# A change to a kernel

A Trainium2 kernel in raw Bass. Each change is traced through the code before it is run; then its result is given, and at the end why.

## The inputs

The reference program's inputs, by name, type and shape:

~~~text
x: float32 [8, 256, 128]
cond_8: float32 [8, 8]
L0_cond_W_base: float32 [128, 128]
L0_cond_b_base: float32 [128]
L0_cond_As: float32 [8, 16, 128]
L0_cond_Bs: float32 [8, 128, 16]
L0_ffn_ln1_w: float32 [128]
L0_ffn_ln1_b: float32 [128]
L0_ffn_ln2_w: float32 [128]
L0_ffn_ln2_b: float32 [128]
L0_ffn_smha_sim: float32 [128, 8]
L0_ffn_smha_gates: float32 [8]
L0_ffn_q_proj: float32 [8, 128, 128]
L0_ffn_k_proj: float32 [8, 128, 128]
L0_ffn_v_proj: float32 [8, 128, 128]
L0_ffn_o_proj: float32 [8, 128, 128]
L0_ffn_moe_sim: float32 [128, 8]
L0_ffn_moe_gates: float32 [8]
L0_ffn_w1: float32 [8, 128, 128]
L0_ffn_w2: float32 [8, 128, 128]
L1_cond_W_up: float32 [8, 256, 128]
L1_cond_b_up: float32 [8, 256]
L1_cond_W_gate: float32 [8, 256, 128]
L1_cond_b_gate: float32 [8, 256]
L1_cond_W_down: float32 [8, 128, 256]
L1_cond_b_down: float32 [8, 128]
L1_ffn_wg: float32 [128, 16]
L1_ffn_bg: float32 [16]
L1_ffn_w1: float32 [16, 128, 32]
L1_ffn_b1: float32 [16, 32]
L1_ffn_w2: float32 [16, 32, 128]
L1_ffn_b2: float32 [16, 128]
L1_ffn_gamma: float32 [128]
L1_ffn_beta: float32 [128]
L2_cond_skill_gate: float32 [8, 128, 512]
L2_cond_skill_up: float32 [8, 128, 512]
L2_cond_skill_down: float32 [8, 512, 128]
L2_cond_shared_gate: float32 [128, 512]
L2_cond_shared_up: float32 [128, 512]
L2_cond_shared_down: float32 [512, 128]
L2_ffn_phi_w: float32 [2048, 128]
L2_ffn_phi_b: float32 [2048]
L2_ffn_expert_w: float32 [64, 128, 128]
L2_ffn_expert_b: float32 [64, 128]
L3_cond_weight: float32 [8, 128, 128]
L3_cond_mask: float32 [128, 128]
L3_cond_bias: float32 [128]
L3_ffn_Wq: float32 [128, 128]
L3_ffn_Wk_c: float32 [128, 32]
L3_ffn_Wv_c: float32 [128, 32]
L3_ffn_Wk: float32 [32, 128]
L3_ffn_Wv: float32 [32, 128]
L3_ffn_Wo: float32 [128, 128]
L3_ffn_W_shared_in: float32 [128, 512]
L3_ffn_W_shared_out: float32 [256, 128]
L3_ffn_W1_shared: float32 [128, 512]
L3_ffn_W2_experts: float32 [8, 256, 128]
L3_ffn_Wg_gate: float32 [128, 2]
L3_ffn_We_gate: float32 [128, 8]
L3_ffn_group_bias: float32 [2]
L3_ffn_expert_bias: float32 [8]
L3_ffn_norm1_w: float32 [128]
L3_ffn_norm2_w: float32 [128]
~~~

## The kernel

This version passes the check below. Parts that the changes do not touch are left out, as marked.

~~~python
import numpy as np
import concourse.bass as bass
from concourse import mybir
from contextlib import ExitStack
F32 = mybir.dt.float32
BF16 = mybir.dt.bfloat16
U32 = mybir.dt.uint32
I32 = mybir.dt.int32
ALU = mybir.AluOpType
ACT = mybir.ActivationFunctionType
X = mybir.AxisListType.X
P = 128
T = 256
K = 2
NB = 8
U = 2
NI = NB // U
E = 8
EPS = 1e-5
RMS_EPS = 1e-6
NEG = -1e30
HEADS, DH = 16, 8
AVM = 64 + 8
STACK = 9 * DH
DC = 32
HALF = 1024
NSLOT = 64
PSLOT = 32
ST = 16
HEADW = 4 * P + NB + 4 + 4 * 8 + 2 * 16
SCALE0 = float(1.0 / np.sqrt(np.float32(P)))
SCALE3 = float(1.0 / np.sqrt(np.float32(DH)))
CONSTS = {}
def _constants():
    cols = []
    def put(name, a):
        a = np.asarray(a, np.float32)
        full = np.zeros((P, a.shape[1]), np.float32)
        full[:a.shape[0]] = a
        at = sum(c.shape[1] for c in cols)
        CONSTS[name] = (at, at + a.shape[1], a.shape[0])
        cols.append(full)
    k = np.arange(P)
    put("ident", np.eye(P))
    put("ones", np.ones((P, P)))
    put("causal", np.concatenate([np.where(k[None] <= k[:, None], 0, NEG), np.zeros((P, P)),
                                  np.where(k[None] <= k[:, None], 0, NEG)], 1))
    put("selR", (k[:, None] % 32 == 2 * (k[:, None] // 32) + np.arange(2 * P)[None] // P))
    put("samep", (k[:, None] % PSLOT == k[None] % PSLOT))
    pair = np.arange(0, DH, 2, dtype=np.float32) / np.float32(DH)
    inv = (np.float32(1.0) / np.float32(10000.0) ** pair).astype(np.float32)
    ang = np.arange(T, dtype=np.float32)[:, None] * inv[None]
    d = k % DH
    put("cos", np.cos(ang)[:, d // 2].T)
    put("sin", np.sin(ang)[:, d // 2].T * np.where(d % 2 == 0, -1, 1)[:, None])
    put("headg", (k[:, None] % 32 // DH == np.arange(4)[None]))
    c8 = np.arange(8 * P)[None]
    put("selM", (k[:, None] % 32 == 16 * (c8 // (4 * P)) + 4 * (c8 % (4 * P) // P) + c8 % P // 32))
    put("selD", (np.arange(64)[:, None] % 32 == np.arange(HALF)[None] // PSLOT))
    put("selP", (np.arange(64)[:, None] % PSLOT == k[None] % PSLOT))
    put("selG", ((k[:, None] % 32 < 8) & (k[:, None] % 4 == np.arange(4 * P)[None] // P)))
    put("ones3", np.ones((3, P)))
    put("later", np.tril(np.ones((3, 2)), -1))
    return np.concatenate(cols, 1)
_CONST_ARRAY = _constants()
NF32 = CONSTS["selM"][0]
NBF = CONSTS["ones3"][1] - NF32
ORDER_A = {
    "SP": """
# ... lines 70 to 79 left out
    UG0.5 SPR0.7 O1.6 UG1.5 QK.7 DN.5 NT1.6 SC.7 L1G.5 LOG1.6 VT.7 PT.7 MH0.6 AT.7 MH1.6 GTR1.6 SPR1.6 O1.7
    MOE.6 NT1.7 UG0.6 LOG1.7 MH0.7 UG1.6 MH1.7 GTR1.7 DN.6 SPR1.7 L1G.6 MOE.7 UG0.7 UG1.7 DN.7 L1G.7""",
    "ACT": """
    AF0.0 GX0.0 RX.0 GTR0.0 RW0.0 RW1.0 AF0.1 CV.0 QKC.0 EX.0 GX0.1 VC.0 PTC.0 GTR0.1 RW0.1 RW1.1 QKC.1 VC.1 AF1.0 AF0.2
    EX.1 PTC.1 GX1.0 GU0.0 GU1.0 GTR1.0 GX0.2 GTR0.2 AF1.1 SI0.0 RW0.2 RW1.2 SI1.0 GU0.1 AF0.3 GX1.1 GU1.1 DN.0
    QKC.2 GTR1.1 LX.0 GX0.3 EX.2 VC.2 PTC.2 GTR0.3 RW0.3 RW1.3 SI0.1 QKC.3 SI1.1 AF1.2 DN.1 EX.3 LX.1 AF0.4
    GX1.2 GU0.2 VC.3 PTC.3 GTR1.2 GU1.2 GX0.4 GTR0.4 AF1.3 SI0.2 RW0.4 RW1.4 SI1.2 GU0.3 DN.2 GU1.3 GX1.3 AF0.5
# ... lines 87 to 106 left out
ORDER_BD = {
# ... lines 108 to 209 left out
class Signals:
    def __init__(self, sem):
# ... lines 212 to 214 left out
        self.consts_loaded = sem("consts_loaded")
        self.spread_loaded = sem("spread_loaded")
        self.qk_loaded = sem("qk_loaded")
        self.cond_diff = sem("cond_diff")
        self.consts_bf = sem("consts_bf")
# ... lines 220 to 251 left out
        self.gate_ready = sem("gate_ready")
        self.gate_T = sem("gate_T")
        self.gateT_ready = sem("gateT_ready")
# ... lines 255 to 271 left out
        self.route_T = sem("route_T")
        self.mask_ready = sem("mask_ready")
        self.b_loaded = sem("b_loaded")
        self.phib_ready = sem("phib_ready")
        self.parts_stored = sem("parts_stored")
        self.parts_loaded = sem("parts_loaded")
        self.yr_ready = sem("yr_ready")
# ... lines 279 to 298 left out
        self.lg_mm = sem("lg_mm")
# ... lines 300 to 302 left out
        self.mdT_ready = sem("mdT_ready")
# ... lines 304 to 366 left out
def build(nc, A, out):
    with ExitStack() as ctx:
        def sb(name, shape, dt=F32):
            return ctx.enter_context(nc.sbuf_tensor(name, shape, dt))
        def per_stream(name, shape, dt=F32):
            return [sb(f"{name}{u}", shape, dt) for u in range(U)]
        PS = [ctx.enter_context(nc.psum_tensor(f"ps{u}", [P, 4, 512], F32)) for u in range(U)]
        PF = [PS[u][:, :, :].rearrange("p b c -> p (b c)") for u in range(U)]
        cst = sb("cst", [P, NF32])
        cbf = sb("cbf", [P, NBF], BF16)
        cpart = sb("cpart", [P, 2])
        condc = sb("condc", [P, NB, E])
        def con(name):
            a, b, rows = CONSTS[name]
            if a >= NF32:
                return cbf[0:rows, a - NF32:b - NF32]
            return cst[0:rows, a:b]
        ident, identb = con("ident"), sb("identb", [P, P], BF16)
        ones = con("ones")
        cos, sin = con("cos"), con("sin")
        arena_words = 35382
        arena = sb("arena", [P, arena_words])
        def region(first=0):
            at = [first]
            def take(shape, dt=F32):
                n = int(np.prod(shape[1:]))
                words = n if dt != BF16 else (n + 1) // 2
                v = arena[0:shape[0], at[0]:at[0] + words]
                at[0] += words
                assert at[0] <= arena_words, at[0]
                if dt != F32:
                    v = v.bitcast(dt)
                if len(shape) == 3:
                    v = v.rearrange("p (a b) -> p a b", a=shape[1])
                if len(shape) == 4:
                    v = v.rearrange("p (a b c) -> p a b c", a=shape[1], b=shape[2])
                return v
            return take
# ... lines 405 to 425 left out
        ta = region(NB * P + 2 * HALF + 8 * P + 4 + 2 * P + 2 + 12 * P)
# ... lines 427 to 429 left out
        def in_head(n):
            head_at[0] += n
            return head[:, head_at[0] - n:head_at[0]]
# ... lines 433 to 442 left out
        EXPW = 3 * T + 5
        wexp = [ta([P, EXPW]) for _ in range(U)]
        hsT = [yT[0][:, :, :], yT[1][:, :, :], ta([P, K, P])]
        def gate_pairs(shape):
            return [[ta(shape) for _ in range(U)] for _ in range(2)]
        nhT = [nT, [xC[u][:, :].rearrange("p (k d) -> p k d", k=K) for u in range(U)]]
        nrm, nsq = [nC, x1C], [sqC, y1C]
        gate_words = ta([P, NB * P])
        gate4 = [[gate_words[:, (2 * g + u) * T:(2 * g + u + 1) * T].rearrange("p (k c r) -> p k c r", k=K, c=4) for u in range(U)]
                 for g in range(2)]
        gateR = [ta([P, T]) for _ in range(2)]
        selR = con("selR").rearrange("k (h p) -> k h p", h=2)
        lnst, lnmv, lnva, lnrs = (gate_pairs(w) for w in ([P, K, 6], [P, K, 2], [P, K], [P, K]))
        gl_, gd, gs_, gm_ = (gate_pairs([P, K, E]) for _ in range(4))
        gss, grn, glow, gtop = (gate_pairs([P, K]) for _ in range(4))
# ... lines 458 to 462 left out
        cbf_f32 = both8m[:, 0:NBF]
# ... lines 464 to 472 left out
        tb = region()
        w3y = tb([P, NB, P])
        phiC = tb([P, 2 * HALF])
        l1w1, l1w2 = tb([P, 4, P]), tb([P, 4, P])
        l1b1 = tb([P, 4])
        l1b2 = tb([P, 2, P])
        l1g = tb([P, 2])
        shw = tb([P, 12, P])
        phib3 = tb([3, 2 * HALF], BF16)
        HID_AT = NB * P + 2 * HALF + 8 * P + 4 + 2 * P + 2 + 12 * P + HALF
        hid = [tb([P, 4, T]) for _ in range(NB)]
        skw = [tb([P, 2, 12, P]) for _ in range(U)]
# ... lines 485 to 489 left out
        phib_d = nc.dram_tensor("phib_scratch", (3, 2 * HALF), BF16).ap()
        nmd = tb([P, 16])
        nmd3 = [tb([P, P], BF16) for _ in range(2)]
        mdT = [tb([64, P], BF16) for _ in range(2)]
        dsum = tb([P, 32])
        nmc = tb([P, K, 4, 32])
        mcn = tb([P, K, 32])
# ... lines 497 to 499 left out
        rden = tb([P, K, 16])
        den_hi, den_lo, q_hi, q_lo, prod, rem = (H3[1][:, a, :].rearrange("p (k b e) -> p k b e", k=K, b=NB)
                                                 for a in range(6))
        rR, rRb = tb([P, T]), tb([P, T], BF16)
        rm8 = tb([P, 8])
        eD = [tb([P, K, HALF]) for _ in range(U)]
        td = region()
        csF = td([P, NB * P])
        td([P, 2 * HALF])
        ytl = td([P, ST, P])
# ... lines 510 to 535 left out
        EBB_AT = HID_AT + 10 * 2048 + 2048 + 2048 + 8 * P + 2 * P + 11 * ST + P
# ... lines 537 to 560 left out
        s = Signals(lambda name: ctx.enter_context(nc.semaphore(name)))
        out_stored = [s.out_stored0, s.out_stored1]
        second = [s.second0, s.second1]
        def at(b, n=1, k=0):
            return n * b + k + 1
        def loaded(b, dmas):
            return 16 * NI + 16 * dmas * (b // 2 + 1)
        def walk(order, step):
            for word in order.split():
                name, b = word.split(".")
                step(name, int(b))
        def nth(engine, steps, word):
            words = ORDER_A[engine].split()
            return sum(w.split(".")[0] in steps.split() for w in words[:words.index(word) + 1])
        w0_loads = [(w0[n], "L0_" + k) for n, k in (("q", "q_proj"), ("k", "k_proj"), ("v", "v_proj"), ("o", "o_proj"),
                                                    ("w1", "w1"), ("w2", "w2"))]
        FIRST = CONSTS["causal"][0]
        SPREAD = CONSTS["samep"][0]
        b_loads = [(l1w1, "l1w1"), (l1w2, "l1w2"), (l1b1, "l1b1"), (l1b2, "l1b2"), (l1g, "l1g"), (shw, "shared"),
                   (phiC, "phiC"), (phib, "phib"), (w3raw[:, :, :], "w3"), (mask3[:, :], "mask3")]
        c_loads = [(ebb, "expert_b")]
        d_loads = [(b3c, "bias3"), (wq, "Wq"), (wqs, "Wqs"), (wk, "Wk"),
# ... lines 583 to 587 left out
        def _(sp):
            sp.dma_start(head, A["head"]).then_inc(s.setup_loaded, 16)
            sp.dma_start(cst[:, 0:FIRST], A["consts_f"][:, 0:FIRST]).then_inc(s.setup_loaded, 16)
            for dst, src in w0_loads[:2]:
                sp.dma_start(dst, A[src]).then_inc(s.qk_loaded, 16)
            for dst in (cond, condc):
                sp.dma_start(dst[:, :, :], A["cond_bc"]).then_inc(s.spread_loaded, 16)
            sp.dma_start(cst[:, FIRST:SPREAD], A["consts_f"][:, FIRST:SPREAD]).then_inc(s.spread_loaded, 16)
            sp.dma_start(cbf_f32, A["consts_b"]).then_inc(s.consts_loaded, 16)
            sp.dma_start(cpart[:, :], A["consts_p"]).then_inc(s.consts_loaded, 16)
            for dst, src in w0_loads[2:]:
                sp.dma_start(dst, A[src]).then_inc(s.w0_loaded, 16)
            sp.dma_start(cst[:, SPREAD:], A["consts_f"][:, SPREAD:]).then_inc(s.b_loaded, 16)
            for dst, n in b_loads:
                sp.dma_start(dst, A[n]).then_inc(s.b_loaded, 16)
            sp.wait_ge(s.route_cond_ready, 1)
            def step_a(n, b):
                u = b % 2
                if n == "LE":
                    e = sp.value_load(idx[0:1, b, 0:1], min_val=0, max_val=E - 1)
                    if b >= 2:
                        sp.wait_ge(s.y1_ready, at(b - 2))
                    sp.dma_start(wexp[u], A["l1_experts"][e]).then_inc(second[u], 16)
            walk(ORDER_A["SP"], step_a)
            sp.wait_ge(s.a_done, 1)
            def step_b(n, b):
                u = b % 2
                if n == "LOAD":
                    chosen = [sp.value_load(idx[0:1, b, m:m + 1], min_val=0, max_val=E - 1) for m in range(2)]
                    if b >= 2:
                        sp.wait_ge(s.uC_mm, at(b - 2))
                    for m in range(2):
                        sp.dma_start(skw[u][:, m], A["skills"][chosen[m]]).then_inc(second[u], 16)
                if n in ("EWA", "EWB"):
                    h = ("EWA", "EWB").index(n)
                    sp.wait_ge(s.z_mm, at(4 * h + 3))
                    sp.dma_start(ew_c[h], A["expert_w"][h]).then_inc(s.ew_loaded, 16)
                if n == "EBD":
                    sp.wait_ge(s.xt_added, 4 * NB)
                    sp.wait_ge(s.mcT_ready, NB)
                    sp.wait_ge(s.selp_loaded, 16)
                    for dst, n in c_loads:
                        sp.dma_start(dst, A[n]).then_inc(s.c_loaded, 16)
                    for dst, n in d_loads:
                        sp.dma_start(dst, A[n]).then_inc(s.d_loaded, 16)
            def step_d(n, b):
                u = b % 2
                if n == "ST":
                    sp.wait_ge(s.out_ready, at(b))
                    sp.dma_start(out[b], xC[u][:, :]).then_inc(out_stored[u], 16)
            def step_bd(n, b):
                step_b(n, b)
                step_d(n, b)
            walk(ORDER_BD["SP"], step_bd)
            for u in range(2):
                sp.wait_ge(out_stored[u], 16 * NI)
            sp.sem_inc(s.stores_left, 1)
        @block.tensor
        def _(pe):
# ... lines 647 to 655 left out
            def step_a(n, b):
# ... lines 657 to 672 left out
                for g in range(2):
# ... lines 674 to 679 left out
                    if n == f"LOG{g}":
                        if b == 0:
                            pe.wait_ge(s.weff_ready, 2)
                        pe.wait_ge(s.nC_ready, nth("ACT", "AF0 AF1", f"AF{g}.{b}"))
                        for k in range(K):
                            mm(bank[:, k * 16:k * 16 + E], nrm[g][u][:, k * P:(k + 1) * P], sims[g], start=True, stop=True)
                        pe.wait_ge(s.sq_ready, nth("ACT", "AF0 AF1", f"AF{g}.{b}"))
                        for k in range(K):
                            last = mm(bank[:, k * 16 + E:k * 16 + E + 1], nsq[g][u][:, k * P:(k + 1) * P], ones[:, 0:1],
                                      start=True, stop=True)
                        last.then_inc(s.logit_mm, 1)
                    if n == f"GTR{g}":
                        pe.wait_ge(s.gate_ready, nth("DVE", "GE0 GE1", f"GE{g}.{b}"))
                        for k in range(K):
                            last = tr(bank[:, T + k * P:T + (k + 1) * P], gate4[g][u][:, k].rearrange("p c r -> p (c r)"), ident)
                        last.then_inc(s.gate_T, 1)
                    if n == f"SPR{g}":
                        pe.wait_ge(s.gateT_ready, nth("ACT", "GTR0 GTR1", f"GTR{g}.{b}"))
                        if g == 0 and b == 0:
                            pe.wait_ge(s.spread_loaded, 16 * 3)
                            pe.wait_ge(s.weff_ready, 3)
                        if g == 0 and b >= 2:
                            pe.wait_ge(s.hid_scaled, at(b - 2, 2, 1))
# ... lines 703 to 708 left out
                        last.then_inc(s.gate_bc, 1)
                if n == "QK":
                    if b == 0:
                        pe.wait_ge(s.qk_loaded, 32)
                    else:
                        pe.wait_ge(s.attn_scaled, at(b - 1, 2, 1))
                    for j, w in enumerate(("q", "k")):
# ... lines 716 to 799 left out
                    last.then_inc(s.l1_logit_mm, 1)
            walk(ORDER_A["PE"], step_a)
            pe.wait_ge(s.b_loaded, all_b)
            pe.wait_ge(s.consts_bf, 1)
            pe.wait_ge(s.a_done, 1)
            for b in range(NB):
                if b == 3:
# ... lines 807 to 814 left out
                        last = mm(PS[1][:, (2 * b + h) % 4, j * T:(j + 1) * T], l1w1[:, 2 * h + j, :], uR[:, b, :],
                                  start=True, stop=True)
                    last.then_inc(s.l1_hid_mm, 1)
            selM = con("selM").rearrange("k (a j p) -> k a j p", a=2, j=4)
            selD = con("selD")
            low, high = PS[0], PS[1]
            def step_b(n, b):
                u = b % 2
                pair = slice(32 * (b // 2), 32 * (b // 2) + 32)
                for h in range(2):
                    if n == f"BC{h}":
                        if h == 0:
                            if b == 0:
                                pe.wait_ge(s.mask_ready, 1)
                            else:
                                pe.wait_ge(s.zn_aff, at(b - 1))
                        else:
                            pe.wait_ge(s.l1_hid_ready, at(b, 2, 0))
                        for j in range(2):
                            last = mm(low[:, 1, j * T:(j + 1) * T], selM[pair, b % 2, 2 * h + j, :], rRb[pair, :], start=True, stop=True)
                        last.then_inc(s.l1_bc_mm, 1)
                if n == "Z":
                    pe.wait_ge(s.l1_hid_ready, at(b, 2, 1))
                    if b > 0:
                        pe.wait_ge(s.zn_ready, at(b - 1))
                    for k in range(K):
                        o = low[:, 0, k * P:(k + 1) * P]
                        for j in range(4):
                            mm(o, hid[b][:, j, k * P:(k + 1) * P], l1w2[:, j, :], start=j == 0, stop=False)
                        mm(o, rR[pair, k * P:(k + 1) * P], l1b2[pair, b % 2, :], start=False, stop=False)
                        last = mm(o, uR[:, b, k * P:(k + 1) * P], ident, start=False, stop=True)
                    last.then_inc(s.z_mm, 1)
                if n == "ZT":
# ... lines 848 to 886 left out
                for st_ in range(8):
                    h, k, c = st_ // 4, st_ // 2 % 2, st_ % 2
                    if n == f"LG{st_}":
                        if st_ < 2:
                            pe.wait_ge(s.uC_ready, at(b))
                            if b == 0:
                                pe.wait_ge(s.parts_loaded, 16)
                            else:
                                pe.wait_ge(s.eD_ready, at(b - 1, 8, 6 + c))
                        else:
                            pe.wait_ge(s.eD_ready, at(b, 8, st_ - 2))
                        col = h * HALF + c * 512
                        mm(high[:, c, :], uR[:, b, k * P:(k + 1) * P], phiC[:, col:col + 512], start=True, stop=False)
                        mm(high[:, c, :], con("ones3"), phib3[:, col:col + 512], start=False, stop=True).then_inc(s.lg_mm, 1)
                    if n == f"MT{st_}":
                        pe.wait_ge(s.md_ready, at(b, 8, st_))
                        if st_ > 0:
                            pe.wait_ge(s.mdT_ready, at(b, 8, st_ - 1))
                        elif b > 0:
                            pe.wait_ge(s.mcT_ready, at(b - 1))
                        tr(high[:, 3, P + 64 * c:P + 64 * (c + 1)].bitcast(BF16), nmd3[c], identb[:, :]).then_inc(s.md_T, 1)
                    if n == f"SH{st_}":
                        pe.wait_ge(s.mdT_ready, at(b, 8, st_))
                        pe.wait_ge(s.lg_read, at(b, 8, st_))
                        mm(high[:, c, :], mdT[c], selD[:, 0:512], start=False, stop=True,
# ... lines 912 to 1140 left out
            def step_bd(n, b):
                step_b(n, b)
                step_d(n, b)
            walk(ORDER_BD["PE"], step_bd)
        @block.scalar
        def _(act):
# ... lines 1147 to 1156 left out
            def step_a(n, b):
                u = b % 2
                for g in range(2):
# ... lines 1160 to 1172 left out
                    if n == f"GX{g}":
                        act.wait_ge(s.gdiff, nth("DVE", "GB0 GB1", f"GB{g}.{b}"))
                        av(gd[g][u], gd[g][u], ACT.Exp).then_inc(s.gexp, 1)
                    if n == f"GTR{g}":
                        act.wait_ge(s.gate_T, nth("PE", "GTR0 GTR1", f"GTR{g}.{b}"))
                        if b > 0:
                            act.wait_ge(s.gate_bc, nth("PE", "SPR0 SPR1", f"SPR{g}.{b - 1}"))
                        av(gateR[g], bank[:, T:2 * T], ACT.Copy).then_inc(s.gateT_ready, 1)
                for h in range(2):
                    if n == f"RW{h}":
                        act.wait_ge(s.gate_bc, nth("PE", "SPR0 SPR1", f"SPR0.{b}"))
                        if b >= 2:
                            act.wait_ge(s.attn_scaled, at(b - 2, 2, 1))
                        av(rwB[u][:, 4 * h:4 * h + 4, :].rearrange("p e t -> p (e t)"),
                           wide[:, 2 * h:2 * h + 2, :].rearrange("p c t -> p (c t)"), ACT.Copy).then_inc(s.gateB_ready, 1)
                    if n == f"GU{h}":
                        act.wait_ge(s.moe_hid, at(b, 2, h))
# ... lines 1190 to 1194 left out
                    act.wait_ge(s.cond_diff, 1)
                    av(cond[:, :, :], cond[:, :, :], ACT.Exp)
                    av(wsel[:, :, :], wsel[:, :, :], ACT.Exp).then_inc(s.sig_exp, 1)
                if n == "CV":
                    act.wait_ge(s.consts_loaded, 32)
                    av(cbf[:, :], cbf_f32, ACT.Copy)
                    av(identb[:, :], ident, ACT.Copy).then_inc(s.consts_bf, 1)
                if n == "QKC":
                    act.wait_ge(s.qk_mm, at(b))
                    if b >= 2:
                        act.wait_ge(s.score_mm, at(b - 2))
                    av(qkC[u].rearrange("p a t -> p (a t)"), mid, ACT.Copy).then_inc(s.qk_ready, 1)
                if n == "VC":
                    act.wait_ge(s.v_mm, at(b))
                    if b >= 2:
                        act.wait_ge(s.attn_mm, at(b - 2))
                    av(vT[u].rearrange("p k d -> p (k d)"), tail[:, 0:T], ACT.Copy).then_inc(s.v_ready, 1)
                if n == "EX":
                    act.wait_ge(s.mx_ready, at(b))
# ... lines 1214 to 1216 left out
                if n == "PTC":
                    act.wait_ge(s.prob_T, at(b))
                    if b >= 2:
                        act.wait_ge(s.attn_mm, at(b - 2))
                    av(attT[u], mid[:, 0:3 * P], ACT.Copy).then_inc(s.probT_ready, 1)
                for j in range(2):
                    if n == f"SI{j}":
# ... lines 1224 to 1243 left out
            def step_b(n, b):
                u = b % 2
                if n == "ZT":
                    act.wait_ge(s.zn_T, at(b))
                    if b >= 2:
                        act.wait_ge(s.x2_ready, at(b - 2))
                    av(sqC[u][:, :], low[:, 1, 0:T], ACT.Identity, scale=l1g[:, 0:1],
                       bias=l1g[:, 1:2]).then_inc(s.zn_aff, 1)
                for q in range(6):
                    if n == f"SG{q}":
                        act.wait_ge(s.sk_gate, at(b, 6, q))
                        if q == 0 and b >= 2:
                            act.wait_ge(s.uC_mm, at(b - 2))
                        av(H3[u][:, 2 * q:2 * q + 2, :].rearrange("p a t -> p (a t)"), low[:, 2, :],
                           ACT.Gelu_apprx_tanh).then_inc(s.sk_gelu, 1)
                if n == "UC":
                    act.wait_ge(s.uC_mm, at(b))
                    av(uR[:, b, :], low[:, 2, 0:T], ACT.Copy).then_inc(s.uC_ready, 1)
                if n == "UT":
                    act.wait_ge(s.uC_T, at(b))
                    if b >= 2:
                        act.wait_ge(s.xt_mm, at(b - 2, 4, 3))
                    av(uT[u].rearrange("p k d -> p (k d)"), low[:, 3, 0:T], ACT.Copy).then_inc(s.uT_ready, 1)
                for st_ in range(8):
                    h, k, c = st_ // 4, st_ // 2 % 2, st_ % 2
                    if n == f"MT{st_}":
                        act.wait_ge(s.md_T, at(b, 8, st_))
                        av(mdT[c], high[0:64, 3, P + 64 * c:P + 64 * (c + 1)].bitcast(BF16), ACT.Copy).then_inc(s.mdT_ready, 1)
                    if n == f"SH{st_}":
                        act.wait_ge(s.lg_shift, at(b, 8, st_))
                        if k == 0 and c == 0 and b > 0:
                            act.wait_ge(s.xt_mm, at(b - 1, 4, 2 * h + 1))
                        av(eD[h][:, k, c * 512:(c + 1) * 512], high[:, c, :], ACT.Exp).then_inc(s.eD_ready, 1)
                if n == "MC":
                    act.wait_ge(s.mc_T, at(b))
                    av(mcR[0:64, b, :], high[0:64, 3, 0:P].bitcast(BF16), ACT.Copy).then_inc(s.mcT_ready, 1)
                for h in range(2):
                    if n == f"JT{h}":
                        act.wait_ge(s.yn_ready, h + 1)
                        act.wait_ge(s.uC_mm, NB)
                        for t in range(8 * h, 8 * h + 8):
                            last = av(xn[:, t, :], xacc[:, t, :], ACT.Tanh, scale=rstd16[:, t:t + 1], bias=nb16[:, t:t + 1])
                        last.then_inc(s.xn_ready, 1)
                    if n == f"JN{h}":
                        act.wait_ge(s.xn_T, h + 1)
                        av(xnC[:, h * 1024:(h + 1) * 1024], PF[0][:, 1024:2048], ACT.Copy).then_inc(s.xn_copied, 1)
            low, scores = PS[0], PS[1]
            def step_d(n, b):
# ... lines 1292 to 1358 left out
            def step_bd(n, b):
                step_b(n, b)
                step_d(n, b)
            walk(ORDER_BD["ACT"], step_bd)
        @block.vector
        def _(dve):
            V = nc.vector
# ... lines 1366 to 1401 left out
            def step_a(n, b):
# ... lines 1403 to 1442 left out
                for g in range(2):
# ... lines 1444 to 1478 left out
                    if n == f"GB{g}":
# ... lines 1480 to 1491 left out
                        V.scalar_tensor_tensor(D, L, 0.0, top0.unsqueeze(2).to_broadcast(full), ALU.max,
                                               ALU.subtract).then_inc(s.gdiff, 1)
                        for k in range(K):
                            V.match_replace(S[:, k, :], m8[:, k, :], L[:, k, :], 9.0)
                        dr()
                        V.tensor_tensor(L, L, low0.unsqueeze(2).to_broadcast(full), ALU.is_gt)
                        dr()
                        V.scalar_tensor_tensor(S, S, 0.0, L, ALU.is_gt, ALU.mult)
                    if n == f"GE{g}":
                        D, S, den1 = gd[g][u], gs_[g][u], glow[g][u]
                        dr()
                        dve.wait_ge(s.gexp, nth("ACT", "GX0 GX1", f"GX{g}.{b}"))
                        if b >= 2:
                            dve.wait_ge(s.gate_T, nth("PE", "GTR0 GTR1", f"GTR{g}.{b - 2}"))
                        V.tensor_tensor(D, D, S, ALU.mult)
                        dr()
                        V.reduce_sum(den1, D, X)
                        dr()
                        V.reciprocal(den1, den1)
                        dr()
                        four = [P, K, 4, E]
                        V.tensor_tensor(gate4[g][u][:, :, :, 0:E], D.unsqueeze(2).to_broadcast(four),
                                        den1.unsqueeze(2).unsqueeze(3).to_broadcast(four), ALU.mult).then_inc(s.gate_ready, 1)
                for h in range(2):
                    half = slice(4 * h, 4 * h + 4)
                    if n == f"S8A{h}":
# ... lines 1518 to 1532 left out
                if n == "MXA":
                    dve.wait_ge(s.score_mm, at(b))
                    if b == 0:
                        dve.wait_ge(s.spread_loaded, 48)
                    if b >= 2:
                        dve.wait_ge(s.prob_T, at(b - 2))
# ... lines 1539 to 1615 left out
                dr()
            V.tensor_scalar(rR, rR, 0.0, None, ALU.is_lt)
            dr()
            V.tensor_copy(rRb, rR)
            dr().then_inc(s.mask_ready, 1)
            low, high = PS[0], PS[1]
            def step_b(n, b):
                u = b % 2
# ... lines 1624 to 1859 left out
            def step_bd(n, b):
                step_b(n, b)
                step_d(n, b)
            walk(ORDER_BD["DVE"], step_bd)
        @block.gpsimd
        def _(pool):
            G = nc.gpsimd
# ... lines 1867 to 1869 left out
            def step_a(n, b):
# ... lines 1871 to 1880 left out
                if n == "PH":
                    pool.wait_ge(s.b_loaded, all_b)
                    for j in range(3):
                        G.tensor_copy(phib_parts[:, j, :], phib)
                        pool.drain()
                        if j < 2:
                            G.tensor_tensor(phib, phib, phib_parts[:, j, :], ALU.subtract)
                            pool.drain()
                    pool.dma_start(phib_d.rearrange("j (p q) -> p j q", q=16), phib_parts[:, :, :]).then_inc(s.parts_stored, 16)
                if n == "PX":
                    pool.wait_ge(s.consts_bf, 1)
                    G.tensor_copy(selPx[0:64], con("selP").unsqueeze(1).to_broadcast([64, ST, P]))
                    pool.drain()
                    G.memset(mcR[64:67, :, :], 1.0)
                    pool.drain()
            walk(ORDER_A["POOL"], step_a)
            pool.wait_ge(s.a_done, 1)
            for c in range(2):
                G.memset(nmd3[c], 0.0)
            G.memset(mc3, 0.0)
            G.memset(xacc[:, :, :], 0.0)
            pool.drain().then_inc(s.phib_ready, 1)
            pool.wait_ge(s.parts_stored, 16)
            pool.dma_start(phib3, phib_d).then_inc(s.parts_loaded, 16)
            pool.dma_start(selPx[64:67].rearrange("k a p -> k (a p)"), phib_d).then_inc(s.selp_loaded, 16)
            def step_b(n, b):
                u = b % 2
                if n == "RSZ":
                    pool.wait_ge(s.zn_stats, 2 * NB + at(b))
                    G.tensor_scalar(varz[u], mv[u][:, :, 1], EPS, None, ALU.add)
                    pool.drain()
                    G.tensor_tensor(rstd[u][:, :], varz[u], half_neg, ALU.pow).then_inc(s.zn_rstd, 1)
                for h in range(2):
                    half = slice(8 * h, 8 * h + 8)
                    if n == f"JR{h}":
                        pool.wait_ge(s.xn_pre, h + 1)
                        G.tensor_scalar(var16[:, half], mv16[:, half, 1], EPS, None, ALU.add)
                        pool.drain()
                        G.tensor_tensor(rstd16[:, half], var16[:, half], neg16, ALU.pow).then_inc(s.yr_ready, 1)
                batches = [P, NB, P]
                if n == "W":
                    if b == 0:
                        pool.wait_ge(s.spread_loaded, 48)
                        G.tensor_tensor(w3raw[:, :, :], w3raw[:, :, :], mask3[:, :].unsqueeze(1).to_broadcast([P, E, P]), ALU.mult)
                    pool.drain()
                    y = condc[:, :, b:b + 1].to_broadcast(batches)
                    w = w3raw[:, b:b + 1, :].to_broadcast(batches)
                    G.tensor_tensor(wb3[:, :, :] if b == 0 else w3y[:, :, :], w, y, ALU.mult)
                if n == "WA" and b > 0:
                    pool.drain()
                    G.tensor_tensor(wb3[:, :, :], wb3[:, :, :], w3y[:, :, :], ALU.add)
                if n == "VZ":
                    pool.wait_ge(s.xt_added, 4 * NB)
                    G.memset(nmp, 0.0)
                    for c in range(2):
                        G.memset(V3[c], 0.0)
                    pool.drain()
                    for c in range(2):
                        G.memset(V3[c][:, :, :, DH:DH + 1], 1.0)
                    pool.drain().then_inc(s.wb3_ready, 1)
# ... lines 1941 to 1970 left out
            def step_bd(n, b):
                step_b(n, b)
                step_d(n, b)
            walk(ORDER_BD["POOL"], step_bd)
def _lay(a, *shape):
    return np.ascontiguousarray(a.reshape(*shape))
def kernel(**kw):
# ... lines 1978 to 1983 left out
    l1, l2, l3 = "L1_ffn_", "L2_cond_", "L3_ffn_"
# ... lines 1985 to 1993 left out
    shared = np.concatenate([cols4(v[l2 + "shared_gate"]), cols4(v[l2 + "shared_up"]),
                             v[l2 + "shared_down"].reshape(4, P, P).transpose(1, 0, 2)], 1)
    swap = np.arange(P) ^ 1
    ew = v["L2_ffn_expert_w"].transpose(1, 0, 2).reshape(P, 2, 32 * P).transpose(1, 0, 2)
    eb = np.repeat(v["L2_ffn_expert_b"].reshape(ST, 4, P).transpose(1, 0, 2), PSLOT, axis=0)
    phi = v["L2_ffn_phi_w"].T
    pairs = np.zeros((4, 2, 16, 2, P), np.float32)
    for a in range(2):
        pairs[:, a, :, a, :] = v[l1 + "b2"]
    pairs = pairs.reshape(P, 2, P)
    ca = _CONST_ARRAY
    A_np = {
        "x": v["x"].transpose(0, 2, 1),
# ... lines 2007 to 2016 left out
        "l1_experts": experts, "skills": skills, "shared": shared,
        "l1w1": v[l1 + "w1"].transpose(1, 0, 2).reshape(P, 4, P),
        "l1w2": v[l1 + "w2"].reshape(4, P, P).transpose(1, 0, 2),
        "l1b1": v[l1 + "b1"].reshape(4, P).T, "l1b2": pairs,
        "l1g": np.stack([v[l1 + "gamma"], v[l1 + "beta"]], 1),
        "phiC": phi, "phib": v["L2_ffn_phi_b"].reshape(P, 16),
        "expert_w": ew, "expert_b": eb,
# ... lines 2024 to 2036 left out
    A = {n: nc.dram_tensor("in_" + n, a.shape, F32, kind="ExternalInput").ap() for n, a in A_np.items()}
    out = nc.dram_tensor("out", (NB, P, T), F32, kind="ExternalOutput").ap()
# ... lines 2039 to 2042 left out
~~~

## The check

Each version is built for the chip and then run in the instruction-level simulator with its race detector on. The run must end, and the outputs must be finite and agree with the reference within bounds. A version can fail by a data race, a semaphore race, a deadlock, NaN or inf, wrong values, a read of memory that it has not written, or a refusal by the build. The simulator fills memory that was never written with NaN and refuses most reads of bytes that still belong to an earlier tile.

## Change 1, to the kernel above

~~~diff
--- before.py
+++ after.py
@@ -45,7 +45,6 @@
     put("ones", np.ones((P, P)))
     put("causal", np.concatenate([np.where(k[None] <= k[:, None], 0, NEG), np.zeros((P, P)),
                                   np.where(k[None] <= k[:, None], 0, NEG)], 1))
-    put("selR", (k[:, None] % 32 == 2 * (k[:, None] // 32) + np.arange(2 * P)[None] // P))
     put("samep", (k[:, None] % PSLOT == k[None] % PSLOT))
     pair = np.arange(0, DH, 2, dtype=np.float32) / np.float32(DH)
     inv = (np.float32(1.0) / np.float32(10000.0) ** pair).astype(np.float32)
@@ -54,8 +53,10 @@
     put("cos", np.cos(ang)[:, d // 2].T)
     put("sin", np.sin(ang)[:, d // 2].T * np.where(d % 2 == 0, -1, 1)[:, None])
     put("headg", (k[:, None] % 32 // DH == np.arange(4)[None]))
-    c8 = np.arange(8 * P)[None]
-    put("selM", (k[:, None] % 32 == 16 * (c8 // (4 * P)) + 4 * (c8 % (4 * P) // P) + c8 % P // 32))
+    put("rowb", (k[:, None] // 16 == np.arange(NB)[None]))
+    c4 = np.arange(4 * P)[None]
+    put("selR", (k[:, None] % 32 < 3 * E) & (k[:, None] % E == 2 * (k[:, None] // 32) + np.arange(2 * P)[None] // P))
+    put("selM", (k[:, None] % 16 == 4 * (c4 // P) + c4 % P // 32))
     put("selD", (np.arange(64)[:, None] % 32 == np.arange(HALF)[None] // PSLOT))
     put("selP", (np.arange(64)[:, None] % PSLOT == k[None] % PSLOT))
     put("selG", ((k[:, None] % 32 < 8) & (k[:, None] % 4 == np.arange(4 * P)[None] // P)))
@@ -63,7 +64,7 @@
     put("later", np.tril(np.ones((3, 2)), -1))
     return np.concatenate(cols, 1)
 _CONST_ARRAY = _constants()
-NF32 = CONSTS["selM"][0]
+NF32 = CONSTS["selR"][0]
 NBF = CONSTS["ones3"][1] - NF32
 ORDER_A = {
     "SP": """
@@ -80,7 +81,7 @@
     UG0.5 SPR0.7 O1.6 UG1.5 QK.7 DN.5 NT1.6 SC.7 L1G.5 LOG1.6 VT.7 PT.7 MH0.6 AT.7 MH1.6 GTR1.6 SPR1.6 O1.7
     MOE.6 NT1.7 UG0.6 LOG1.7 MH0.7 UG1.6 MH1.7 GTR1.7 DN.6 SPR1.7 L1G.6 MOE.7 UG0.7 UG1.7 DN.7 L1G.7""",
     "ACT": """
-    AF0.0 GX0.0 RX.0 GTR0.0 RW0.0 RW1.0 AF0.1 CV.0 QKC.0 EX.0 GX0.1 VC.0 PTC.0 GTR0.1 RW0.1 RW1.1 QKC.1 VC.1 AF1.0 AF0.2
+    AF0.0 GX0.0 CVA.0 RX.0 GTR0.0 RW0.0 RW1.0 AF0.1 QKC.0 CV.0 EX.0 GX0.1 VC.0 PTC.0 GTR0.1 RW0.1 RW1.1 QKC.1 VC.1 AF1.0 AF0.2
     EX.1 PTC.1 GX1.0 GU0.0 GU1.0 GTR1.0 GX0.2 GTR0.2 AF1.1 SI0.0 RW0.2 RW1.2 SI1.0 GU0.1 AF0.3 GX1.1 GU1.1 DN.0
     QKC.2 GTR1.1 LX.0 GX0.3 EX.2 VC.2 PTC.2 GTR0.3 RW0.3 RW1.3 SI0.1 QKC.3 SI1.1 AF1.2 DN.1 EX.3 LX.1 AF0.4
     GX1.2 GU0.2 VC.3 PTC.3 GTR1.2 GU1.2 GX0.4 GTR0.4 AF1.3 SI0.2 RW0.4 RW1.4 SI1.2 GU0.3 DN.2 GU1.3 GX1.3 AF0.5
@@ -272,6 +273,7 @@
         self.route_T = sem("route_T")
         self.mask_ready = sem("mask_ready")
         self.b_loaded = sem("b_loaded")
+        self.l1b2_loaded = sem("l1b2_loaded")
         self.phib_ready = sem("phib_ready")
         self.parts_stored = sem("parts_stored")
         self.parts_loaded = sem("parts_loaded")
@@ -381,10 +383,13 @@
             if a >= NF32:
                 return cbf[0:rows, a - NF32:b - NF32]
             return cst[0:rows, a:b]
+        def con_all_rows(name):
+            a, b, _ = CONSTS[name]
+            return cbf[:, a - NF32:b - NF32]
         ident, identb = con("ident"), sb("identb", [P, P], BF16)
         ones = con("ones")
         cos, sin = con("cos"), con("sin")
-        arena_words = 35382
+        arena_words = 35396
         arena = sb("arena", [P, arena_words])
         def region(first=0):
             at = [first]
@@ -447,10 +452,10 @@
             return [[ta(shape) for _ in range(U)] for _ in range(2)]
         nhT = [nT, [xC[u][:, :].rearrange("p (k d) -> p k d", k=K) for u in range(U)]]
         nrm, nsq = [nC, x1C], [sqC, y1C]
-        gate_words = ta([P, NB * P])
-        gate4 = [[gate_words[:, (2 * g + u) * T:(2 * g + u + 1) * T].rearrange("p (k c r) -> p k c r", k=K, c=4) for u in range(U)]
+        gate_words = ta([P, 4 * P])
+        gate4 = [[gate_words[:, (2 * g + u) * P:(2 * g + u + 1) * P].bitcast(BF16).rearrange("p (k c r) -> p k c r", k=K, c=4) for u in range(U)]
                  for g in range(2)]
-        gateR = [ta([P, T]) for _ in range(2)]
+        gateR = [ta([P, T], BF16) for _ in range(2)]
         selR = con("selR").rearrange("k (h p) -> k h p", h=2)
         lnst, lnmv, lnva, lnrs = (gate_pairs(w) for w in ([P, K, 6], [P, K, 2], [P, K], [P, K]))
         gl_, gd, gs_, gm_ = (gate_pairs([P, K, E]) for _ in range(4))
@@ -475,10 +480,10 @@
         phiC = tb([P, 2 * HALF])
         l1w1, l1w2 = tb([P, 4, P]), tb([P, 4, P])
         l1b1 = tb([P, 4])
-        l1b2 = tb([P, 2, P])
+        tb([P, 2 * P])
         l1g = tb([P, 2])
         shw = tb([P, 12, P])
-        phib3 = tb([3, 2 * HALF], BF16)
+        phib3 = tb([P, 2 * HALF], BF16)
         HID_AT = NB * P + 2 * HALF + 8 * P + 4 + 2 * P + 2 + 12 * P + HALF
         hid = [tb([P, 4, T]) for _ in range(NB)]
         skw = [tb([P, 2, 12, P]) for _ in range(U)]
@@ -490,7 +495,7 @@
         phib_d = nc.dram_tensor("phib_scratch", (3, 2 * HALF), BF16).ap()
         nmd = tb([P, 16])
         nmd3 = [tb([P, P], BF16) for _ in range(2)]
-        mdT = [tb([64, P], BF16) for _ in range(2)]
+        mdT = [tb([P, P], BF16) for _ in range(2)]
         dsum = tb([P, 32])
         nmc = tb([P, K, 4, 32])
         mcn = tb([P, K, 32])
@@ -500,9 +505,10 @@
         rden = tb([P, K, 16])
         den_hi, den_lo, q_hi, q_lo, prod, rem = (H3[1][:, a, :].rearrange("p (k b e) -> p k b e", k=K, b=NB)
                                                  for a in range(6))
-        rR, rRb = tb([P, T]), tb([P, T], BF16)
+        rR, rRb = tb([P, T]), tb([P, NB, T], BF16)
         rm8 = tb([P, 8])
         eD = [tb([P, K, HALF]) for _ in range(U)]
+        l1b2 = tb([P, NB, P])
         td = region()
         csF = td([P, NB * P])
         td([P, 2 * HALF])
@@ -576,7 +582,7 @@
                                                     ("w1", "w1"), ("w2", "w2"))]
         FIRST = CONSTS["causal"][0]
         SPREAD = CONSTS["samep"][0]
-        b_loads = [(l1w1, "l1w1"), (l1w2, "l1w2"), (l1b1, "l1b1"), (l1b2, "l1b2"), (l1g, "l1g"), (shw, "shared"),
+        b_loads = [(l1w1, "l1w1"), (l1w2, "l1w2"), (l1b1, "l1b1"), (l1g, "l1g"), (shw, "shared"),
                    (phiC, "phiC"), (phib, "phib"), (w3raw[:, :, :], "w3"), (mask3[:, :], "mask3")]
         c_loads = [(ebb, "expert_b")]
         d_loads = [(b3c, "bias3"), (wq, "Wq"), (wqs, "Wqs"), (wk, "Wk"),
@@ -588,12 +594,13 @@
         def _(sp):
             sp.dma_start(head, A["head"]).then_inc(s.setup_loaded, 16)
             sp.dma_start(cst[:, 0:FIRST], A["consts_f"][:, 0:FIRST]).then_inc(s.setup_loaded, 16)
+            sp.dma_start(cbf_f32[:, 0:2 * P], A["consts_b"][:, 0:2 * P]).then_inc(s.qk_loaded, 16)
             for dst, src in w0_loads[:2]:
                 sp.dma_start(dst, A[src]).then_inc(s.qk_loaded, 16)
             for dst in (cond, condc):
                 sp.dma_start(dst[:, :, :], A["cond_bc"]).then_inc(s.spread_loaded, 16)
             sp.dma_start(cst[:, FIRST:SPREAD], A["consts_f"][:, FIRST:SPREAD]).then_inc(s.spread_loaded, 16)
-            sp.dma_start(cbf_f32, A["consts_b"]).then_inc(s.consts_loaded, 16)
+            sp.dma_start(cbf_f32[:, 2 * P:], A["consts_b"][:, 2 * P:]).then_inc(s.consts_loaded, 16)
             sp.dma_start(cpart[:, :], A["consts_p"]).then_inc(s.consts_loaded, 16)
             for dst, src in w0_loads[2:]:
                 sp.dma_start(dst, A[src]).then_inc(s.w0_loaded, 16)
@@ -610,6 +617,7 @@
                     sp.dma_start(wexp[u], A["l1_experts"][e]).then_inc(second[u], 16)
             walk(ORDER_A["SP"], step_a)
             sp.wait_ge(s.a_done, 1)
+            sp.dma_start(l1b2, A["l1b2"]).then_inc(s.l1b2_loaded, 16)
             def step_b(n, b):
                 u = b % 2
                 if n == "LOAD":
@@ -691,12 +699,13 @@
                     if n == f"GTR{g}":
                         pe.wait_ge(s.gate_ready, nth("DVE", "GE0 GE1", f"GE{g}.{b}"))
                         for k in range(K):
-                            last = tr(bank[:, T + k * P:T + (k + 1) * P], gate4[g][u][:, k].rearrange("p c r -> p (c r)"), ident)
+                            last = tr(bank[:, T:T + P].bitcast(BF16)[:, k * P:(k + 1) * P],
+                                      gate4[g][u][:, k].rearrange("p c r -> p (c r)"), identb[:, :])
                         last.then_inc(s.gate_T, 1)
                     if n == f"SPR{g}":
                         pe.wait_ge(s.gateT_ready, nth("ACT", "GTR0 GTR1", f"GTR{g}.{b}"))
                         if g == 0 and b == 0:
-                            pe.wait_ge(s.spread_loaded, 16 * 3)
+                            pe.wait_ge(s.consts_bf, 16 // 16)
                             pe.wait_ge(s.weff_ready, 3)
                         if g == 0 and b >= 2:
                             pe.wait_ge(s.hid_scaled, at(b - 2, 2, 1))
@@ -709,7 +718,7 @@
                         last.then_inc(s.gate_bc, 1)
                 if n == "QK":
                     if b == 0:
-                        pe.wait_ge(s.qk_loaded, 32)
+                        pe.wait_ge(s.qk_loaded, 48)
                     else:
                         pe.wait_ge(s.attn_scaled, at(b - 1, 2, 1))
                     for j, w in enumerate(("q", "k")):
@@ -800,7 +809,7 @@
                     last.then_inc(s.l1_logit_mm, 1)
             walk(ORDER_A["PE"], step_a)
             pe.wait_ge(s.b_loaded, all_b)
-            pe.wait_ge(s.consts_bf, 1)
+            pe.wait_ge(s.consts_bf, 2)
             pe.wait_ge(s.a_done, 1)
             for b in range(NB):
                 if b == 3:
@@ -815,33 +824,34 @@
                         last = mm(PS[1][:, (2 * b + h) % 4, j * T:(j + 1) * T], l1w1[:, 2 * h + j, :], uR[:, b, :],
                                   start=True, stop=True)
                     last.then_inc(s.l1_hid_mm, 1)
-            selM = con("selM").rearrange("k (a j p) -> k a j p", a=2, j=4)
-            selD = con("selD")
+            selM = con("selM").rearrange("k (j p) -> k j p", j=4)
+            selD = con_all_rows("selD")
+            ones_rows = con_all_rows("ones3")
             low, high = PS[0], PS[1]
             def step_b(n, b):
                 u = b % 2
-                pair = slice(32 * (b // 2), 32 * (b // 2) + 32)
                 for h in range(2):
                     if n == f"BC{h}":
                         if h == 0:
-                            if b == 0:
-                                pe.wait_ge(s.mask_ready, 1)
-                            else:
+                            pe.wait_ge(s.mask_ready, at(b))
+                            if b > 0:
                                 pe.wait_ge(s.zn_aff, at(b - 1))
                         else:
                             pe.wait_ge(s.l1_hid_ready, at(b, 2, 0))
                         for j in range(2):
-                            last = mm(low[:, 1, j * T:(j + 1) * T], selM[pair, b % 2, 2 * h + j, :], rRb[pair, :], start=True, stop=True)
+                            last = mm(low[:, 1, j * T:(j + 1) * T], selM[:, 2 * h + j, :], rRb[:, b, :], start=True, stop=True)
                         last.then_inc(s.l1_bc_mm, 1)
                 if n == "Z":
                     pe.wait_ge(s.l1_hid_ready, at(b, 2, 1))
                     if b > 0:
                         pe.wait_ge(s.zn_ready, at(b - 1))
+                    else:
+                        pe.wait_ge(s.l1b2_loaded, 16)
                     for k in range(K):
                         o = low[:, 0, k * P:(k + 1) * P]
                         for j in range(4):
                             mm(o, hid[b][:, j, k * P:(k + 1) * P], l1w2[:, j, :], start=j == 0, stop=False)
-                        mm(o, rR[pair, k * P:(k + 1) * P], l1b2[pair, b % 2, :], start=False, stop=False)
+                        mm(o, rR[:, k * P:(k + 1) * P], l1b2[:, b, :], start=False, stop=False)
                         last = mm(o, uR[:, b, k * P:(k + 1) * P], ident, start=False, stop=True)
                     last.then_inc(s.z_mm, 1)
                 if n == "ZT":
@@ -897,7 +907,7 @@
                             pe.wait_ge(s.eD_ready, at(b, 8, st_ - 2))
                         col = h * HALF + c * 512
                         mm(high[:, c, :], uR[:, b, k * P:(k + 1) * P], phiC[:, col:col + 512], start=True, stop=False)
-                        mm(high[:, c, :], con("ones3"), phib3[:, col:col + 512], start=False, stop=True).then_inc(s.lg_mm, 1)
+                        mm(high[:, c, :], ones_rows, phib3[:, col:col + 512], start=False, stop=True).then_inc(s.lg_mm, 1)
                     if n == f"MT{st_}":
                         pe.wait_ge(s.md_ready, at(b, 8, st_))
                         if st_ > 0:
@@ -1177,7 +1187,7 @@
                         act.wait_ge(s.gate_T, nth("PE", "GTR0 GTR1", f"GTR{g}.{b}"))
                         if b > 0:
                             act.wait_ge(s.gate_bc, nth("PE", "SPR0 SPR1", f"SPR{g}.{b - 1}"))
-                        av(gateR[g], bank[:, T:2 * T], ACT.Copy).then_inc(s.gateT_ready, 1)
+                        av(gateR[g], bank[:, T:T + P].bitcast(BF16), ACT.Copy).then_inc(s.gateT_ready, 1)
                 for h in range(2):
                     if n == f"RW{h}":
                         act.wait_ge(s.gate_bc, nth("PE", "SPR0 SPR1", f"SPR0.{b}"))
@@ -1195,10 +1205,13 @@
                     act.wait_ge(s.cond_diff, 1)
                     av(cond[:, :, :], cond[:, :, :], ACT.Exp)
                     av(wsel[:, :, :], wsel[:, :, :], ACT.Exp).then_inc(s.sig_exp, 1)
+                if n == "CVA":
+                    av(identb[:, :], ident, ACT.Copy)
+                    act.wait_ge(s.qk_loaded, 48)
+                    av(cbf[:, 0:2 * P], cbf_f32[:, 0:2 * P], ACT.Copy).then_inc(s.consts_bf, 1)
                 if n == "CV":
                     act.wait_ge(s.consts_loaded, 32)
-                    av(cbf[:, :], cbf_f32, ACT.Copy)
-                    av(identb[:, :], ident, ACT.Copy).then_inc(s.consts_bf, 1)
+                    av(cbf[:, 2 * P:], cbf_f32[:, 2 * P:], ACT.Copy).then_inc(s.consts_bf, 1)
                 if n == "QKC":
                     act.wait_ge(s.qk_mm, at(b))
                     if b >= 2:
@@ -1268,7 +1281,7 @@
                     h, k, c = st_ // 4, st_ // 2 % 2, st_ % 2
                     if n == f"MT{st_}":
                         act.wait_ge(s.md_T, at(b, 8, st_))
-                        av(mdT[c], high[0:64, 3, P + 64 * c:P + 64 * (c + 1)].bitcast(BF16), ACT.Copy).then_inc(s.mdT_ready, 1)
+                        av(mdT[c], high[:, 3, P + 64 * c:P + 64 * (c + 1)].bitcast(BF16), ACT.Copy).then_inc(s.mdT_ready, 1)
                     if n == f"SH{st_}":
                         act.wait_ge(s.lg_shift, at(b, 8, st_))
                         if k == 0 and c == 0 and b > 0:
@@ -1498,7 +1511,7 @@
                         dr()
                         V.scalar_tensor_tensor(S, S, 0.0, L, ALU.is_gt, ALU.mult)
                     if n == f"GE{g}":
-                        D, S, den1 = gd[g][u], gs_[g][u], glow[g][u]
+                        D, S, den1, parts = gd[g][u], gs_[g][u], glow[g][u], gate4[g][u]
                         dr()
                         dve.wait_ge(s.gexp, nth("ACT", "GX0 GX1", f"GX{g}.{b}"))
                         if b >= 2:
@@ -1510,8 +1523,16 @@
                         V.reciprocal(den1, den1)
                         dr()
                         four = [P, K, 4, E]
-                        V.tensor_tensor(gate4[g][u][:, :, :, 0:E], D.unsqueeze(2).to_broadcast(four),
-                                        den1.unsqueeze(2).unsqueeze(3).to_broadcast(four), ALU.mult).then_inc(s.gate_ready, 1)
+                        V.tensor_tensor(D, D, den1.unsqueeze(2).to_broadcast([P, K, E]), ALU.mult)
+                        dr()
+                        V.tensor_copy(parts[:, :, :, 0:E], D.unsqueeze(2).to_broadcast(four))
+                        dr()
+                        V.tensor_tensor(D, D, parts[:, :, 0, 0:E], ALU.subtract)
+                        dr()
+                        V.tensor_copy(parts[:, :, :, E:2 * E], D.unsqueeze(2).to_broadcast(four))
+                        dr()
+                        V.tensor_tensor(parts[:, :, :, 2 * E:3 * E], D.unsqueeze(2).to_broadcast(four),
+                                        parts[:, :, :, E:2 * E], ALU.subtract).then_inc(s.gate_ready, 1)
                 for h in range(2):
                     half = slice(4 * h, 4 * h + 4)
                     if n == f"S8A{h}":
@@ -1616,8 +1637,9 @@
                 dr()
             V.tensor_scalar(rR, rR, 0.0, None, ALU.is_lt)
             dr()
-            V.tensor_copy(rRb, rR)
-            dr().then_inc(s.mask_ready, 1)
+            for b in range(NB):
+                V.tensor_scalar(rRb[:, b, :], rR, con("rowb")[:, b:b + 1], None, ALU.mult).then_inc(s.mask_ready, 1)
+            dr()
             low, high = PS[0], PS[1]
             def step_b(n, b):
                 u = b % 2
@@ -1888,20 +1910,21 @@
                             pool.drain()
                     pool.dma_start(phib_d.rearrange("j (p q) -> p j q", q=16), phib_parts[:, :, :]).then_inc(s.parts_stored, 16)
                 if n == "PX":
-                    pool.wait_ge(s.consts_bf, 1)
+                    pool.wait_ge(s.consts_bf, 2)
                     G.tensor_copy(selPx[0:64], con("selP").unsqueeze(1).to_broadcast([64, ST, P]))
                     pool.drain()
                     G.memset(mcR[64:67, :, :], 1.0)
                     pool.drain()
             walk(ORDER_A["POOL"], step_a)
             pool.wait_ge(s.a_done, 1)
+            G.memset(phib3, 0.0)
             for c in range(2):
                 G.memset(nmd3[c], 0.0)
             G.memset(mc3, 0.0)
             G.memset(xacc[:, :, :], 0.0)
             pool.drain().then_inc(s.phib_ready, 1)
             pool.wait_ge(s.parts_stored, 16)
-            pool.dma_start(phib3, phib_d).then_inc(s.parts_loaded, 16)
+            pool.dma_start(phib3[0:3, :], phib_d).then_inc(s.parts_loaded, 16)
             pool.dma_start(selPx[64:67].rearrange("k a p -> k (a p)"), phib_d).then_inc(s.selp_loaded, 16)
             def step_b(n, b):
                 u = b % 2
@@ -1997,10 +2020,10 @@
     ew = v["L2_ffn_expert_w"].transpose(1, 0, 2).reshape(P, 2, 32 * P).transpose(1, 0, 2)
     eb = np.repeat(v["L2_ffn_expert_b"].reshape(ST, 4, P).transpose(1, 0, 2), PSLOT, axis=0)
     phi = v["L2_ffn_phi_w"].T
-    pairs = np.zeros((4, 2, 16, 2, P), np.float32)
-    for a in range(2):
-        pairs[:, a, :, a, :] = v[l1 + "b2"]
-    pairs = pairs.reshape(P, 2, P)
+    own_rows = np.zeros((NB, 16, NB, P), np.float32)
+    for b in range(NB):
+        own_rows[b, :, b, :] = v[l1 + "b2"]
+    own_rows = own_rows.reshape(P, NB, P)
     ca = _CONST_ARRAY
     A_np = {
         "x": v["x"].transpose(0, 2, 1),
@@ -2017,7 +2040,7 @@
         "l1_experts": experts, "skills": skills, "shared": shared,
         "l1w1": v[l1 + "w1"].transpose(1, 0, 2).reshape(P, 4, P),
         "l1w2": v[l1 + "w2"].reshape(4, P, P).transpose(1, 0, 2),
-        "l1b1": v[l1 + "b1"].reshape(4, P).T, "l1b2": pairs,
+        "l1b1": v[l1 + "b1"].reshape(4, P).T, "l1b2": own_rows,
         "l1g": np.stack([v[l1 + "gamma"], v[l1 + "beta"]], 1),
         "phiC": phi, "phib": v["L2_ffn_phi_b"].reshape(P, 16),
         "expert_w": ew, "expert_b": eb,
~~~

### Trace

1. Hunks in order.
 - `selR` leaves the fp32 constants for the bf16 block and now covers three groups of eight rows. `rowb` [P,8] joins the fp32 block. `selM` halves to 512 columns.
 - `NF32` starts at `selR`.
 - ACT order: new `CVA.0` between `GX0.0` and `RX.0`; `CV.0` moves behind `QKC.0`.
 - New semaphore `l1b2_loaded`, helper `con_all_rows`, arena +14 words.
 - `gate4`, `gateR` become bf16; `gate_words` halves.
 - `l1b2` becomes [P,8,P] at the end of `tb`; `phib3` and `mdT` get 128 rows; `rRb` becomes [P,8,T].
 - DMAs: `consts_b` is split at column 256, `qk_loaded` reaches 48, `l1b2` loads after `a_done`.
 - PE: GTR with `identb`, SPR waits `consts_bf`, BC, Z and LG use full rows.
 - ACT: GTR, CVA, CV, MT copies. DVE: GE splits the gate in three, and there are eight masks. POOL: `phib3` memset, PX wait. Host: `own_rows`.

2. Constants. Old fp32 width: 128+128+384+256+128+256+256+4 = 1540. New: 1540−256+8 = 1292. Old bf16 width: 1024+1024+128+512+128 = 2816. New: 256+512+1024+128+512+128 = 2560. `selR` occupies columns 0 to 255 of the bf16 block, exactly the `0:2 * P` that CVA converts. `FIRST` is 256, and `SPREAD` is now 640, the end of `causal`. `cst` and `cbf` together shrink by more than the arena's 56 added bytes per partition, so space is not tightened.

3. Gate values. Does the three-way split rebuild the gate? D is normalised, `parts[..., 0:E]` takes its bf16 rounding, D loses that part, `E:2 * E` takes the next rounding, and the last group takes the rest. A `dr()` stands between each dependent pair. `selR` selects row 32c+r for r below 24 where r%8 equals 2c+h, so the three parts of one expert are summed. Rows 24 to 31 carry zero weights but must be finite; the initialisation of `gate_words` is left out and stays open. The reuse guard `dve.wait_ge(s.gate_T, ...b - 2...)` precedes the writes at b=2, 3 and 7.

4. Transpose form. The output `bank[:, T:T + P].bitcast(BF16)` holds 256 bf16 in 128 words, one 128-wide half per k. The Trainium skill's PSUM page says that a 2-byte transpose writes aligned pairs, which is correct for unit step and even runs; both halves start on a word and have 128 elements. It also warns that such a transpose clears the bank's bits; only an open accumulation there would suffer, and the LOG matmuls use `start=True, stop=True`. ACT reads bf16 from PSUM, which is legal.

5. Who writes `identb` before its first read? The new reader is PE's `GTR0.0`, with `tr(..., identb[:, :])`. Its only printed wait is `pe.wait_ge(s.gate_ready, nth("DVE", "GE0 GE1", ...))`. The increment is on the last GE0.0 instruction of DVE. GE0.0 waits `s.gexp` for `nth("ACT", "GX0 GX1", "GX0.0")` = 1, fired by `GX0.0`.
 ACT's order is `AF0.0 GX0.0 CVA.0 RX.0 GTR0.0`. The write `av(identb[:, :], ident, ACT.Copy)` is therefore behind the instruction whose increment starts the chain. The chain GX0.0, GE0.0, GTR0.0 does not contain it.

6. Can another wait close that gap? CVA announces itself with `consts_bf`. PE waits it only in SPR: `pe.wait_ge(s.consts_bf, 16 // 16)`. SPR0.0 first waits `gateT_ready`, which ACT's GTR0.0 sends after PE's GTR0.0 has signalled `gate_T`. That wait is thus later than the read.
 QK.0 waits `qk_loaded`, a DMA count that says nothing of ACT. ACT's QKC.0 is behind its GTR0.0, so `qk_ready` cannot reach PE first. LOG0.0's `weff_ready` of 2 must be met before GX0.0 can run, hence before CVA.
 The remaining route is RX.0's `sig_exp`, if DVE waited for it between GB0.0 and GE0.0. The DVE order and the consumer of `sig_exp` are left out. No printed line closes the pair.

7. Does timing excuse it? The copy probably ends long before GE0.0's chain of vector instructions does, so the value may be right. That is elapsed time and not an order; the Trainium skill's overview says that engines run in parallel and synchronise only through semaphores. The old GTR used the fp32 `ident`, loaded by a setup DMA, and needed no ACT result. For later GTRs the SPR0.0 wait precedes on PE, so only GTRs ahead of SPR0.0 are exposed.

8. `consts_bf` counting. ACT increments in CVA, then CV. SPR needs `selR` only, so 1 suffices. PE after phase A and POOL PX use the rest and wait for 2. QK waits 48, which is all three DMAs. `consts_loaded` still has two DMAs and 32. CV runs after QKC.0 and before EX.0; the writers of `both8m` are left out.

9. Mask and bias. `rowb` keeps rows 16b to 16b+15 in `rRb[:, b, :]`. For b=0, 3 and 7, `selM` with k%16 then picks only that batch's experts. `mask_ready` rises one per mask, and BC0 waits b+1: 1, 4, 8. `rowb` comes with `b_loaded`; PE waits `all_b` before the routing work, though the DVE wait is left out. `all_b` is not printed; `b_loads` now has nine entries, and a count taken from its length stays right.
 In Z the full `rR` meets `l1b2[:, b, :]`, zero outside the batch's own rows. Z at b=0 waits `l1b2_loaded` 16, matching one DMA after `a_done`.

10. Full-row operands. `con_all_rows` reads zero padding made by `full = np.zeros`. POOL memsets all of `phib3` after `a_done`, drains, and only then loads rows 0 to 2; LG waits `parts_loaded`. The transpose of `nmd3`, [P,P], writes all 128 rows that `mdT` now copies, and POOL zeroes `nmd3`. These close. `l1b2`'s overlap with later regions near `EBB_AT` (6918+26160 = 33078) is guarded for `ebb` by `xt_added` of 4*NB; the other overlays are left out.

11. Weighing. The counts, shapes and arithmetic agree. The first fault met is the unordered pair on `identb`: ACT writes it in CVA.0, PE reads it in GTR0.0, and the only printed wait is satisfied by an increment from before the write. Only a left-out DVE wait on `sig_exp` ahead of GE0.0 could order them. The forecast is that the race detector reports a data race.

Verdict before the run: it fails with a data race (chance of passing: 35 in 100).

### Result

The version failed with a data race.

~~~text
RaceCondition: Single-core race (core 0)
READ(identb) without proper synchronization with prior op WRITE(identb) which is Activation instruction #14, but this READ is only synchronized with Activation instructions through #13.
Prior Instruction I-5657 : ACT Activation out=[dt.bfloat16@identb_set:[[128, 128], [1, 128]]] in=[dt.float32@cst_set:[[1292, 128], [1, 128]], 0, 1, 0] func=ActivationFunctionType.Copy 
Current Instruction I-496 :  PE Matmult wait:S[gate_ready]>=1 out=[dt.bfloat16@ps1_set+512:[[4096, 128], [1, 128]]] in=[dt.bfloat16@identb_set:[[128, 128], [1, 128]], dt.bfloat16@arena_set+33048:[[70792, 128], [1, 128]]] start_tensor_calc=True stop_tensor_calc=True is_transpose=True tile_size=(128, 128) tile_position=(0, 0) 
~~~

## Trying a fix

Step 5 named this pair. Activation #14 is CVA's `identb` copy; I-496 is PE's GTR0.0 transpose, whose `gate_ready` wait covers Activation only through #13. The repair must order CVA before GTR0.0; PE waiting for `consts_bf` there does so without moving ACT work.

~~~diff
--- before.py
+++ after.py
@@ -698,4 +698,6 @@
                         last.then_inc(s.logit_mm, 1)
                     if n == f"GTR{g}":
+                        if g == 0 and b == 0:
+                            pe.wait_ge(s.consts_bf, 1)
                         pe.wait_ge(s.gate_ready, nth("DVE", "GE0 GE1", f"GE{g}.{b}"))
                         for k in range(K):
~~~

The first `consts_bf` increment is on the copy after the `identb` write in CVA, so count 1 covers both. CVA needs only `qk_loaded` 48 beyond the earlier ACT work, and no later PE step, so no deadlock is added. CV's increment follows CVA's on ACT, so the count is safe. The main risk is a second fault in overlays or initialisation among the left-out lines; a pass is likelier. Chance of passing: 80 in 100.

The patched version passed the check.

The pass confirms that the `consts_bf` wait orders the `identb` copy before GTR0.0; the patched version was not run on a chip. It cures the fault with a real dependence and keeps the change. GTR0.0 now also waits for CVA's `cbf` copy and for `qk_loaded` 48, which it does not itself need. SPR0.0's `16 // 16` wait is redundant.

## Why change 1 failed

The deciding rule is in the Trainium skill's overview: engines run in parallel and order each other only through semaphores, so a wait covers only what precedes its increment. Before the change the transpose read fp32 `ident`, a DMA-loaded operand, so it needed no copy by ACT.

On a chip. The missing order exists there too. GE0.0's vector chain would probably outlast the copy, but nothing guarantees it, and an early read would transpose with wrong identity data (not run).

The trace in hindsight. The forecast was right, and step 5 decided it. Recounted: 1540, 1292, 2816, 2560, 640 and 33078 hold.

Step 6 left the `sig_exp` route open on unseen DVE lines, and tied it to `RX.0` although that branch's name is not printed. The message closes it: no ACT work from the copy onward was ordered before the read. Step 6 also says that PE waits `consts_bf` "only in SPR"; PE waits it again, for 2, after phase A, which is later still. Step 11's "Only" is too narrow for the same unseen lines: a left-out wait on `consts_bf` ahead of the read would have served as well.

Step 7 says that the old GTR "needed no ACT result". That is true of its `ident` operand only: its `gate_ready` wait already rested on ACT's `gexp`. Step 7's timing estimate was not run.

Rows 24 to 31 in step 3, the unseen waits of step 9 and the overlays of steps 8 and 10 rested on left-out lines; the pass of the patched version, with those lines unchanged, settles them for the simulator. No second fault showed.

To carry over. When an operand is replaced by a copy made on another engine, trace the waits ahead of the read back to the exact increments on the copying engine and check that at least one of them is on the copy itself, is on a later compute instruction or a drain there, or stands behind a wait or an explicit drain there that covers the copy; a later wait on the copy's own semaphore does not cover an earlier read.
